# A change to a kernel

A Trainium2 kernel in raw Bass. Each change is traced through the code before it is run; then its result is given, and at the end why.

## The inputs

From the reference program:

~~~python
kernel_name = 'mk_xattn_ffn_d1_seqx_r8_90b915'
~~~

The reference program's inputs, by name, type and shape:

~~~text
x: float32 [2, 512, 128]
ctx_1024: float32 [2, 77, 128]
L0_xattn_Wq: float32 [128, 128]
L0_xattn_bq: float32 [128]
L0_xattn_Wk: float32 [128, 128]
L0_xattn_bk: float32 [128]
L0_xattn_Wv: float32 [128, 128]
L0_xattn_bv: float32 [128]
L0_xattn_Wo: float32 [128, 128]
L0_xattn_bo: float32 [128]
L0_ffn_switch_w: float32 [128, 8]
L0_ffn_switch_b: float32 [8]
L0_ffn_w1: float32 [8, 128, 512]
L0_ffn_b1: float32 [8, 512]
L0_ffn_w2: float32 [8, 512, 128]
L0_ffn_b2: float32 [8, 128]
~~~

## The kernel

This version passes the check below.

~~~python
from contextlib import ExitStack
import numpy as np
import concourse.bass as bass
from concourse import mybir
P = 128
B, S, D = 2, 512, 128
SK = 77
H, DH = 16, 8
E, F = 8, 512
NTOK = B * S
C = NTOK // P
CB = S // P
G = 4
GD = D // G
HG = H // G
KT = 3
KR = -(-HG * SK // KT)
KC = KT * KR
FC = F // P
NX = C - 1
NT = E + NX
W1, W2 = 0, F
WB = 2 * F
WCOLS = 2 * F + FC
MEAN, RSTD, PROB, TOK = D, D + 1, D + 2, D + 3
ROW = D + 4
EPS = 1e-5
IDENT, UPPER, ONES = 0, P, 2 * P
SEL_HI = 3 * P
SEL_LO = SEL_HI + G * P
VMASK = SEL_LO + G * P
KMASK = VMASK + KT * P
DESC = KMASK + HG
TRI = DESC + E
THRESH = TRI + E * E
JUMP = THRESH + NX
BASE = JUMP + E
TILE_NO = BASE + E
NCONST = TILE_NO + NX
def constants():
    t = np.zeros((P, NCONST), np.float32)
    p = np.arange(P)
    t[:, IDENT:IDENT + P] = np.eye(P)
    t[:, UPPER:UPPER + P] = p[:, None] < p[None, :]
    t[:, ONES:ONES + P] = 1
    for g in range(G):
        for m in range(P):
            at = SEL_HI if m < 2 * GD else SEL_LO
            t[g * GD + m % GD, at + g * P + m] = 1
    for k in range(KT):
        for r in range(KR):
            key = k * KR + r
            if key < HG * SK:
                t[r, VMASK + k * P:VMASK + (k + 1) * P] = (p % GD) // DH == key // SK
    for h in range(HG):
        t[:, KMASK + h] = (p % GD) // DH == h
    e = np.arange(E)
    t[:, DESC:DESC + E] = E - e
    t[:, TRI:TRI + E * E] = (e[None, :] < e[:, None]).reshape(-1)
    t[:, THRESH:THRESH + NX] = P * (1 + np.arange(NX))
    t[:, JUMP:JUMP + E] = (E - 1) * P - P * e
    t[:, BASE:BASE + E] = P * e
    t[:, TILE_NO:TILE_NO + NX] = np.arange(NX)
    return t
def build_program(nc, x, wk4, ctx_t, bk4, w_qvo, rows_1, const, weights, b2, out):
    F32, F32R, BF16, I32 = mybir.dt.float32, mybir.dt.float32r, mybir.dt.bfloat16, mybir.dt.int32
    ALU, ACT, AX = mybir.AluOpType, mybir.ActivationFunctionType, mybir.AxisListType.X
    ctx = ExitStack()
    with ctx:
        def sb(name, shape, dt=F32):
            return ctx.enter_context(nc.sbuf_tensor(name, shape, dt))
        def sem(name):
            return ctx.enter_context(nc.semaphore(name))
        x_sb = sb("x_sb", [P, C, D])
        cst = sb("cst", [P, NCONST])
        wk_sb = sb("wk_sb", [P, D])
        wkrep = sb("wkrep", [P, G, 4, GD])
        bk_sb = sb("bk_sb", [P, G + 1])
        ctx_sb = sb("ctx_sb", [P, B, SK])
        ctxrep = sb("ctxrep", [P, B, KC])
        wq_sb = sb("wq_sb", [P, 3 * D + E])
        brow = sb("brow", [P, 2 * D + E])
        bvm = sb("bvm", [KR, KT, P])
        sel = sb("sel", [P, 2 * G * P], F32R)
        tri_bf = sb("tri_bf", [P, 2 * P], BF16)
        half = sb("half", [P, C])
        stats = sb("stats", [P, C, 6])
        ln1 = sb("ln1", [P, C, 2])
        var_eps = sb("var_eps", [P, C])
        rstd1 = sb("rstd1", [P, C])
        xn = sb("xn", [P, C, D])
        xnT = sb("xnT", [P, B, S])
        q_part = sb("q_part", [P, B, 2, S], F32R)
        q_stack = sb("q_stack", [P, B, G, S], F32R)
        kf = sb("kf", [P, 2, 2 * B * SK])
        kpart = sb("kpart", [P, G, B * SK], F32R)
        kblk = sb("kblk", [P, B, G, KC], F32R)
        vtmp = sb("vtmp", [KR, B, KT * P])
        vblk = sb("vblk", [KR, B, KT, P])
        shared = sb("shared", [P, B * KT * G * S])
        probs = shared[0:KR, :].rearrange("p (b t g s) -> p b t g s", b=B, t=KT, g=G)
        attT = sb("attT", [P, B, S])
        rows = sb("rows", [P, C, ROW])
        xn2T = xnT
        logit = sb("logit", [P, C, E])
        lmax = sb("lmax", [P, C])
        lsub = sb("lsub", [P, C, E])
        lexp = sb("lexp", [P, C, E])
        lsum = sb("lsum", [P, C])
        eq = sb("eq", [P, C, E])
        first = sb("first", [P, C])
        chosen = sb("chosen", [P, C, E], BF16)
        over = sb("over", [P, E, NX])
        extra = sb("extra", [P, E])
        before = sb("before", [P, E, E])
        opened = sb("opened", [P, E])
        jump = sb("jump", [P, E])
        slot8 = sb("slot8", [P, C, E])
        slot = sb("slot", [P, C], I32)
        upto = sb("upto", [1, E])
        cmp_t = sb("cmp_t", [1, NX, E])
        owner_f = sb("owner_f", [1, NX])
        owner = sb("owner", [1, NX], I32)
        blank = sb("blank", [P, ROW])
        w_sb = sb("w_sb", [P, NT, WCOLS])
        hT = shared[:, NT * (ROW + 3 * D + P):NT * (ROW + 3 * D + P) + 3 * F].rearrange("p (i n) -> p i n", i=3)
        b2_sb = sb("b2_sb", [P, NT, D])
        srow, sxn, sxnT, y_sb, o_sb = (
            shared[:, NT * at:NT * (at + n)].rearrange("p (i n) -> p i n", i=NT)
            for at, n in ((0, ROW), (ROW, D), (ROW + D, P), (ROW + D + P, D), (ROW + 2 * D + P, D)))
        pair = [ctx.enter_context(nc.psum_tensor(f"pair{i}", [P, 2, 512], F32)) for i in range(2)]
        bank = [ctx.enter_context(nc.psum_tensor(f"bank{i}", [P, 512], F32)) for i in range(4)]
        k_ps, v_ps = pair[0], pair[1]
        xT_ps = [bank[0], bank[1]]
        q_ps = bank[2]
        stack_ps = [bank[0], bank[3]]
        att_ps = [bank[1], bank[2]]
        y_ps = [bank[0], bank[3]]
        x2T_ps = [bank[1], bank[2]]
        logit_ps = [bank[0], bank[3]]
        rank_ps = pair[0][:, 0, 0:C * E]
        count_ps = pair[0][:, 0, C * E:C * E + E]
        h_ps = [pair[1][:, 0, :], pair[1][:, 1, :]]
        t_ps = [bank[0], bank[1]]
        f_ps = [bank[2], bank[3]]
        slots_dram = nc.dram_tensor("slots_dram", (NT * P, ROW), F32).ap()
        x_in = [sem(f"x_in{b}") for b in range(B)]
        kv_in, qo_in, cst_in, brow_in = sem("kv_in"), sem("qo_in"), sem("cst_in"), sem("brow_in")
        w_in, wx_in, b2_in = sem("w_in"), sem("wx_in"), sem("b2_in")
        blank_ok, blanked, sent, srow_in, stored = (sem("blank_ok"), sem("blanked"), sem("sent"),
                                                    [sem(f"srow_in{i}") for i in range(3)], sem("stored"))
        pool_step, dve_step, act_step = sem("pool_step"), sem("dve_step"), sem("act_step")
        half_ok = sem("half_ok")
        wkrep_ok, ctxrep_ok, bvm_ok, tri_ok, sel_ok = (sem("wkrep_ok"), sem("ctxrep_ok"), sem("bvm_ok"),
                                                       sem("tri_ok"), sem("sel_ok"))
        aggr_ok, rstd_ok, xn_ok, xT_ok, xT_copied = (sem("aggr_ok"), sem("rstd_ok"), sem("xn_ok"),
                                                     sem("xT_ok"), sem("xT_copied"))
        xb_ok, tok_ok = sem("xb_ok"), sem("tok_ok")
        k_ok, k_read, kblk_ok, v_ok, v_read, vblk_ok = (sem("k_ok"), sem("k_read"), sem("kblk_ok"),
                                                        sem("v_ok"), sem("v_read"), sem("vblk_ok"))
        q_ok, qhi_ok, qlo_ok, stack_ok, stacked = (sem("q_ok"), sem("qhi_ok"), sem("qlo_ok"),
                                                   sem("stack_ok"), sem("stacked"))
        score_ok, prob_ok, att_ok, att_copied = sem("score_ok"), sem("prob_ok"), sem("att_ok"), sem("att_copied")
        y_ok, x1_ok, aggr2_ok, rstd2_ok, xn2_ok = (sem("y_ok"), sem("x1_ok"), sem("aggr2_ok"),
                                                   sem("rstd2_ok"), sem("xn2_ok"))
        x2T_ok, x2T_copied, logit_ok, lsub_ok, lexp_ok = (sem("x2T_ok"), sem("x2T_copied"), sem("logit_ok"),
                                                          sem("lsub_ok"), sem("lexp_ok"))
        logit_read, chosen_ok, rank_ok, slot_ok, owner_ok, prob_row_ok = (
            sem("logit_read"), sem("chosen_ok"), sem("rank_ok"), sem("slot_ok"), sem("owner_ok"), sem("prob_row_ok"))
        sxn_ok, sT_ok, sT_copied, h_ok, gelu_ok, f_ok, f_read, o_ok = (
            sem("sxn_ok"), sem("sT_ok"), sem("sT_copied"), sem("h_ok"), sem("gelu_ok"), sem("f_ok"),
            sem("f_read"), sem("o_ok"))
        units = [(b, t, pr) for b in range(B) for t in range(KT) for pr in range(2)]
        srow_parts = [(0, 1), (1, 4), (4, NT)]
        block = ctx.enter_context(nc.Block())
        @block.sync
        def _(sp):
            xv = x.rearrange("(c p) d -> p c d", p=P)
            sp.dma_start(x_sb[:, 0:CB, :], xv[:, 0:CB, :]).then_inc(x_in[0], 16)
            sp.dma_start(x_sb[:, CB:C, :], xv[:, CB:C, :]).then_inc(x_in[1], 16)
            sp.dma_start(wq_sb[:], w_qvo).then_inc(qo_in, 16)
            sp.dma_start(brow[:], rows_1.to_broadcast([P, 2 * D + E])).then_inc(brow_in, 16)
            sp.wait_ge(blank_ok, 2)
            for i in range(NT):
                sp.dma_start(slots_dram[i * P:(i + 1) * P, :], blank[:]).then_inc(blanked, 16)
            for e in range(E):
                sp.dma_start(w_sb[:, e, :], weights[e]).then_inc(w_in, 16)
            sp.dma_start(b2_sb[:, 0:E, :], b2.rearrange("e d -> (e d)").unsqueeze(0).to_broadcast([P, E * D])
                         .rearrange("p (e d) -> p e d", e=E)).then_inc(b2_in, 16)
            sp.wait_ge(owner_ok, 1)
            for i in range(NX):
                e = sp.value_load(owner[0:1, i:i + 1], min_val=0, max_val=E - 1)
                sp.dma_start(w_sb[:, E + i, :], weights[bass.ds(e, 1)].rearrange("e p n -> p (e n)")).then_inc(wx_in, 16)
                sp.dma_start(b2_sb[:, E + i, :], b2[bass.ds(e, 1)].to_broadcast([P, D])).then_inc(wx_in, 16)
            sp.wait_ge(sent, 16 * C)
            for i, (a, z) in enumerate(srow_parts):
                sp.dma_start(srow[:, a:z, :], slots_dram[a * P:z * P, :].rearrange("(n p) r -> p n r", p=P)
                             ).then_inc(srow_in[i], 16)
        @block.gpsimd
        def _(pool):
            gp = nc.gpsimd
            gp.memset(half[:], -0.5).then_inc(half_ok, 1)
            gp.memset(blank[:], 0.0).then_inc(blank_ok, 1)
            pool.wait_ge(blank_ok, 1)
            gp.memset(blank[:, TOK:TOK + 1].bitcast(I32), NTOK).then_inc(blank_ok, 1)
            gp.iota(rows[:, :, TOK:TOK + 1].bitcast(I32).rearrange("p c o -> p (c o)"), pattern=[[P, C]], base=0,
                    channel_multiplier=1).then_inc(tok_ok, 1)
            pool.wait_ge(kv_in, 48)
            gp.tensor_copy(wkrep[:], wk_sb[:].rearrange("p (g d) -> p g d", g=G).unsqueeze(2).to_broadcast([P, G, 4, GD])
                           ).then_inc(wkrep_ok, 1)
            for b in range(B):
                gp.tensor_copy(ctxrep[:, b, 0:HG * SK].rearrange("p (h k) -> p h k", h=HG),
                               ctx_sb[:, b, :].unsqueeze(1).to_broadcast([P, HG, SK])).then_inc(ctxrep_ok, 1)
            gp.memset(ctxrep[:, :, HG * SK:KC], 0.0).then_inc(ctxrep_ok, 1)
            for b in range(B):
                cs = slice(b * CB, (b + 1) * CB)
                pool.wait_ge(aggr_ok, b + 1)
                gp.tensor_scalar(var_eps[:, cs], ln1[:, cs, 1], EPS, None, ALU.add).then_inc(pool_step, 1)
                pool.wait_ge(pool_step, b + 1)
                if b == 0:
                    pool.wait_ge(half_ok, 1)
                gp.tensor_tensor(rstd1[:, cs], var_eps[:, cs], half[:, cs], ALU.pow).then_inc(rstd_ok, 1)
            gp.memset(kblk[:, :, :, HG * SK:KC].bitcast(F32), 0.0).then_inc(kblk_ok, 1)
            pool.wait_ge(brow_in, 16)
            pool.wait_ge(cst_in, 16)
            gp.tensor_tensor(bvm[:], cst[0:KR, VMASK:VMASK + KT * P].rearrange("p (t n) -> p t n", t=KT),
                             brow[0:KR, 0:D].unsqueeze(1).to_broadcast([KR, KT, P]), ALU.mult).then_inc(bvm_ok, 1)
            gp.tensor_copy(tri_bf[:], cst[:, UPPER:UPPER + 2 * P]).then_inc(tri_ok, 1)
            for b in range(B):
                cs = slice(b * CB, (b + 1) * CB)
                pool.wait_ge(xn_ok, C)
                gp.tensor_tensor(x_sb[:, cs, :], x_sb[:, cs, :], brow[:, D:2 * D].unsqueeze(1).to_broadcast([P, CB, D]),
                                 ALU.add).then_inc(xb_ok, 1)
            for b in range(B):
                cs = slice(b * CB, (b + 1) * CB)
                pool.wait_ge(aggr2_ok, b + 1)
                gp.tensor_scalar(var_eps[:, cs], rows[:, cs, RSTD], EPS, None, ALU.add).then_inc(pool_step, 1)
                pool.wait_ge(pool_step, B + b + 1)
                gp.tensor_tensor(rows[:, cs, RSTD], var_eps[:, cs], half[:, cs], ALU.pow).then_inc(rstd2_ok, 1)
            pool.wait_ge(blanked, 16 * NT)
            pool.wait_ge(slot_ok, 1)
            pool.wait_ge(prob_row_ok, 1)
            pool.wait_ge(tok_ok, 1)
            for c in range(C):
                gp.indirect_dma_start(slots_dram, bass.IndirectOffsetOnAxis(ap=slot[:, c:c + 1], axis=0),
                                      rows[:, c, :], None, bounds_check=NT * P - 1, oob_is_err=False).then_inc(sent, 16)
            for i in range(NT):
                pool.wait_ge(o_ok, i + 1)
                gp.indirect_dma_start(out, bass.IndirectOffsetOnAxis(ap=srow[:, i, TOK:TOK + 1].bitcast(I32), axis=0),
                                      o_sb[:, i, :], None, bounds_check=NTOK - 1, oob_is_err=False).then_inc(stored, 16)
            pool.wait_ge(stored, 16 * NT)
        @block.vector
        def _(dve):
            v = nc.vector
            steps = [0]
            def done(ins):
                steps[0] += 1
                ins.then_inc(dve_step, 1)
                dve.wait_ge(dve_step, steps[0])
            def moments(src, dst, ready):
                for c in range(src[0], src[1]):
                    ins = v.bn_stats(stats[:, c, :], src[2][:, c, 0:D])
                done(ins)
                for c in range(src[0], src[1]):
                    ins = v.bn_aggr(dst[:, c, :], stats[:, c, :])
                ins.then_inc(ready, 1)
            for b in range(B):
                dve.wait_ge(x_in[b], 16)
                moments((b * CB, (b + 1) * CB, x_sb), ln1, aggr_ok)
            dve.wait_ge(k_ok, 1)
            dve.wait_ge(cst_in, 16)
            done(v.tensor_tensor(kf[:].rearrange("p a (g k) -> p a g k", g=2),
                                 k_ps[:, :, 0:2 * B * SK].rearrange("p a (g k) -> p a g k", g=2),
                                 bk_sb[:, 0:G].rearrange("p (a g) -> p a g", a=2).unsqueeze(3).to_broadcast([P, 2, 2, B * SK]),
                                 ALU.add))
            kfg = kf[:].rearrange("p a (g k) -> p (a g) k", g=2)
            done(v.tensor_copy(kpart[:], kfg))
            for quad in (1, 3):
                qs = slice(quad * GD, (quad + 1) * GD)
                ins = v.tensor_tensor(kpart[qs], kfg[qs], kpart[qs].bitcast(F32), ALU.subtract)
            done(ins)
            kb = kpart[:].rearrange("p g (b k) -> p b g k", b=B).bitcast(F32)
            for h in range(HG):
                for b in range(B):
                    v.tensor_scalar(kblk[:, b, :, h * SK:(h + 1) * SK], kb[:, b], cst[:, KMASK + h:KMASK + h + 1], None,
                                    ALU.mult).then_inc(kblk_ok, 1)
            for b in range(B):
                dve.wait_ge(rstd_ok, b + 1)
                for c in range(b * CB, (b + 1) * CB):
                    v.tensor_scalar(xn[:, c, :], x_sb[:, c, :], ln1[:, c, 0:1], rstd1[:, c:c + 1],
                                    ALU.subtract, ALU.mult).then_inc(xn_ok, 1)
                if b == 0:
                    v.tensor_copy(sel[:], cst[:, SEL_HI:SEL_HI + 2 * G * P]).then_inc(sel_ok, 1)
            def split_low(b):
                dve.wait_ge(qhi_ok, b + 1)
                v.scalar_tensor_tensor(q_part[:, b, 1, :], q_ps[:], bk_sb[:, G:G + 1], q_part[:, b, 0, :].bitcast(F32),
                                       ALU.add, ALU.subtract).then_inc(qlo_ok, 1)
            def copy_stack(n):
                dve.wait_ge(stack_ok, n + 1)
                v.tensor_copy(q_stack[:, n // G, n % G, :], stack_ps[n % 2][:]).then_inc(stacked, 1)
            split_low(0)
            for n in range(G):
                copy_stack(n)
            dve.wait_ge(v_ok, 1)
            dve.wait_ge(bvm_ok, 1)
            for b in range(B):
                ins = v.tensor_tensor(vtmp[:, b, :], v_ps[0:KR, b, 0:KT * P], cst[0:KR, VMASK:VMASK + KT * P], ALU.mult)
                ins.then_inc(v_read, 1)
            dve.wait_ge(v_read, B)
            for b in range(B):
                v.tensor_tensor(vblk[:, b].rearrange("p t n -> p (t n)"), vtmp[:, b, :],
                                bvm[:].rearrange("p t n -> p (t n)"), ALU.add).then_inc(vblk_ok, 1)
            split_low(1)
            for n in range(G, 2 * G):
                copy_stack(n)
            for b in range(B):
                dve.wait_ge(att_ok, b + 1)
                v.tensor_copy(attT[:, b, :], att_ps[b][:]).then_inc(att_copied, 1)
                cs = slice(b * CB, (b + 1) * CB)
                dve.wait_ge(y_ok, b + 1)
                dve.wait_ge(xb_ok, b + 1)
                ins = v.tensor_tensor(rows[:, cs, 0:D], y_ps[b][:].rearrange("p (c d) -> p c d", c=CB), x_sb[:, cs, :], ALU.add)
                ins.then_inc(x1_ok, 1)
                dve.wait_ge(x1_ok, b + 1)
                moments((b * CB, (b + 1) * CB, rows), rows[:, :, MEAN:RSTD + 1], aggr2_ok)
                dve.wait_ge(rstd2_ok, b + 1)
                for c in range(b * CB, (b + 1) * CB):
                    v.tensor_scalar(xn[:, c, :], rows[:, c, 0:D], rows[:, c, MEAN:MEAN + 1], rows[:, c, RSTD:RSTD + 1],
                                    ALU.subtract, ALU.mult).then_inc(xn2_ok, 1)
                dve.wait_ge(x2T_ok, b + 1)
                v.tensor_copy(xn2T[:, b, :], x2T_ps[b][:]).then_inc(x2T_copied, 1)
                dve.wait_ge(logit_ok, b + 1)
                v.tensor_tensor(logit[:, cs, :], logit_ps[b][:, 0:CB * E].rearrange("p (c e) -> p c e", c=CB),
                                brow[:, 2 * D:2 * D + E].unsqueeze(1).to_broadcast([P, CB, E]), ALU.add).then_inc(logit_read, 1)
            dve.wait_ge(logit_read, B)
            bc = [P, C, E]
            done(v.tensor_reduce(lmax[:], logit[:], AX, ALU.max))
            v.tensor_tensor(lsub[:], logit[:], lmax[:].unsqueeze(2).to_broadcast(bc), ALU.subtract).then_inc(lsub_ok, 1)
            done(v.tensor_tensor(eq[:], logit[:], lmax[:].unsqueeze(2).to_broadcast(bc), ALU.is_equal))
            done(v.tensor_tensor(eq[:], eq[:], cst[:, DESC:DESC + E].unsqueeze(1).to_broadcast(bc), ALU.mult))
            done(v.tensor_reduce(first[:], eq[:], AX, ALU.max))
            v.tensor_tensor(chosen[:], eq[:], first[:].unsqueeze(2).to_broadcast(bc), ALU.is_equal).then_inc(chosen_ok, 1)
            dve.wait_ge(lexp_ok, 1)
            done(v.tensor_reduce(lsum[:], lexp[:], AX, ALU.add))
            v.reciprocal(rows[:, :, PROB], lsum[:]).then_inc(prob_row_ok, 1)
            dve.wait_ge(rank_ok, 1)
            done(v.tensor_tensor(over[:], count_ps.unsqueeze(2).to_broadcast([P, E, NX]),
                                 cst[:, THRESH:THRESH + NX].unsqueeze(1).to_broadcast([P, E, NX]), ALU.is_gt))
            done(v.tensor_reduce(extra[:], over[:], AX, ALU.add))
            done(v.tensor_tensor(before[:], extra[:].unsqueeze(1).to_broadcast([P, E, E]),
                                 cst[:, TRI:TRI + E * E].rearrange("p (e f) -> p e f", e=E), ALU.mult))
            done(v.tensor_reduce(opened[:], before[:], AX, ALU.add))
            done(v.scalar_tensor_tensor(jump[:], opened[:], float(P), cst[:, JUMP:JUMP + E], ALU.mult, ALU.add))
            rk = rank_ps.rearrange("p (c e) -> p c e", c=C)
            done(v.scalar_tensor_tensor(slot8[:], rk, P - 0.5, jump[:].unsqueeze(1).to_broadcast(bc), ALU.is_gt, ALU.mult))
            done(v.tensor_tensor(slot8[:], rk, slot8[:], ALU.add))
            done(v.tensor_tensor(slot8[:], slot8[:], cst[:, BASE:BASE + E].unsqueeze(1).to_broadcast(bc), ALU.add))
            done(v.tensor_tensor(slot8[:], slot8[:], chosen[:], ALU.mult))
            done(v.tensor_reduce(lmax[:], slot8[:], AX, ALU.add))
            v.tensor_copy(slot[:], lmax[:]).then_inc(slot_ok, 1)
            done(v.tensor_tensor(upto[:], opened[0:1, :], extra[0:1, :], ALU.add))
            done(v.tensor_tensor(cmp_t[:], upto[:].unsqueeze(1).to_broadcast([1, NX, E]),
                                 cst[0:1, TILE_NO:TILE_NO + NX].unsqueeze(2).to_broadcast([1, NX, E]), ALU.is_le))
            done(v.tensor_reduce(owner_f[:], cmp_t[:], AX, ALU.add))
            v.tensor_scalar(owner[:], owner_f[:], float(E - 1), None, ALU.min).then_inc(owner_ok, 1)
            def normalise(i):
                for n, (a, z) in enumerate(srow_parts):
                    if i == a:
                        dve.wait_ge(srow_in[n], 16)
                v.tensor_scalar(sxn[:, i, :], srow[:, i, 0:D], srow[:, i, MEAN:MEAN + 1], srow[:, i, RSTD:RSTD + 1],
                                ALU.subtract, ALU.mult).then_inc(sxn_ok, 1)
            def copy_T(i):
                dve.wait_ge(sT_ok, i + 1)
                v.tensor_copy(sxnT[:, i, :], t_ps[i % 2][:, 0:P]).then_inc(sT_copied, 1)
            def finish(i):
                dve.wait_ge(f_ok, i + 1)
                if i == 0:
                    dve.wait_ge(b2_in, 16)
                if i == E:
                    dve.wait_ge(wx_in, 32 * NX)
                v.tensor_tensor(y_sb[:, i, :], f_ps[i % 2][:, 0:D], b2_sb[:, i, :], ALU.add).then_inc(f_read, 1)
                dve.wait_ge(f_read, i + 1)
                v.scalar_tensor_tensor(o_sb[:, i, :], y_sb[:, i, :], srow[:, i, PROB:PROB + 1], srow[:, i, 0:D],
                                       ALU.mult, ALU.add).then_inc(o_ok, 1)
            normalise(0)
            copy_T(0)
            normalise(1)
            for i in range(NT):
                if i + 2 < NT:
                    normalise(i + 2)
                if i + 1 < NT:
                    copy_T(i + 1)
                finish(i)
        @block.scalar
        def _(act):
            a = nc.scalar
            act.dma_start(ctx_sb[:], ctx_t).then_inc(kv_in, 16)
            act.dma_start(wk_sb[:], wk4).then_inc(kv_in, 16)
            act.dma_start(bk_sb[:], bk4).then_inc(kv_in, 16)
            act.dma_start(cst[:], const).then_inc(cst_in, 16)
            def copy_xT(b):
                act.wait_ge(xT_ok, b + 1)
                a.copy(xnT[:, b, :], xT_ps[b][:]).then_inc(xT_copied, 1)
            def split_high(b):
                act.wait_ge(q_ok, b + 1)
                if b == 0:
                    act.wait_ge(kv_in, 48)
                a.activation(q_part[:, b, 0, :], q_ps[:], ACT.Identity, bias=bk_sb[:, G:G + 1]).then_inc(qhi_ok, 1)
            def sigmoid(n):
                b, t, pr = units[n]
                act.wait_ge(score_ok, n + 1)
                a.activation(probs[:, b, t, 2 * pr:2 * pr + 2, :], pair[n % 2][0:KR, :, :], ACT.Sigmoid,
                             scale=float(DH) ** -0.5).then_inc(prob_ok, 1)
            copy_xT(0)
            split_high(0)
            for n in range(len(units)):
                if n == 1:
                    copy_xT(1)
                if n == 2:
                    split_high(1)
                sigmoid(n)
            act.wait_ge(lsub_ok, 1)
            a.activation(lexp[:], lsub[:], ACT.Exp).then_inc(lexp_ok, 1)
            for i in range(NT):
                act.wait_ge(h_ok, i + 1)
                if i >= 3:
                    act.wait_ge(f_ok, i - 2)
                if i == E:
                    act.wait_ge(wx_in, 32 * NX)
                for k in range(FC):
                    a.activation(hT[:, i % 3, k * P:(k + 1) * P], h_ps[i % 2][:, k * P:(k + 1) * P], ACT.Gelu_apprx_tanh,
                                 bias=w_sb[:, i, WB + k:WB + k + 1]).then_inc(gelu_ok, 1)
        @block.tensor
        def _(pe):
            mm, tr = nc.tensor.matmul, nc.tensor.transpose
            ident = cst[:, IDENT:IDENT + P]
            def transpose_x(b):
                for c in range(CB):
                    pe.wait_ge(xn_ok, b * CB + c + 1)
                    ins = tr(xT_ps[b][:, c * P:(c + 1) * P], xn[:, b * CB + c, :], ident)
                ins.then_inc(xT_ok, 1)
            def project_q(b):
                pe.wait_ge(xT_copied, b + 1)
                if b:
                    pe.wait_ge(qlo_ok, b)
                mm(q_ps[:], wq_sb[:, 0:D], xnT[:, b, :], start=True, stop=True).then_inc(q_ok, 1)
            def stack_q(n):
                b, g = n // G, n % G
                if g == 0:
                    pe.wait_ge(qlo_ok, b + 1)
                if n == 0:
                    pe.wait_ge(sel_ok, 1)
                if n >= 2:
                    pe.wait_ge(stacked, n - 1)
                mm(stack_ps[n % 2][:], sel[:, g * P:(g + 1) * P], q_part[:, b, 0, :], start=True, stop=False)
                mm(stack_ps[n % 2][:], sel[:, (G + g) * P:(G + g + 1) * P], q_part[:, b, 1, :], start=False,
                   stop=True).then_inc(stack_ok, 1)
            def score(n):
                b, t, pr = units[n]
                if n == 0:
                    pe.wait_ge(kblk_ok, 1 + HG * B)
                if n == 1:
                    pe.wait_ge(v_read, B)
                if n >= 2:
                    pe.wait_ge(prob_ok, n - 1)
                for j in range(2):
                    g = 2 * pr + j
                    if t == 0:
                        pe.wait_ge(stacked, b * G + g + 1)
                    ins = mm(pair[n % 2][0:KR, j, :], kblk[:, b, g, t * KR:(t + 1) * KR], q_stack[:, b, g, :],
                             start=True, stop=True)
                ins.then_inc(score_ok, 1)
            def attend(b, t):
                pe.wait_ge(prob_ok, 2 * (b * KT + t + 1))
                if t == 0:
                    pe.wait_ge(vblk_ok, B)
                    pe.wait_ge([xT_copied, qlo_ok][b], B)
                for g in range(G):
                    ins = mm(att_ps[b][g * GD:(g + 1) * GD, :], vblk[:, b, t, g * GD:(g + 1) * GD],
                             probs[:, b, t, g, :], start=(t == 0), stop=(t == KT - 1))
                if t == KT - 1:
                    ins.then_inc(att_ok, 1)
            def project_out(b):
                pe.wait_ge(att_copied, b + 1)
                pe.wait_ge(stacked, 2 * G)
                if b:
                    pe.wait_ge(logit_read, 0 + b)
                for c in range(CB):
                    ins = mm(y_ps[b][:, c * D:(c + 1) * D], attT[:, b, c * P:(c + 1) * P], wq_sb[:, 2 * D:3 * D],
                             start=True, stop=True)
                ins.then_inc(y_ok, 1)
            def transpose_x2(b):
                for c in range(CB):
                    pe.wait_ge(xn2_ok, b * CB + c + 1)
                    ins = tr(x2T_ps[b][:, c * P:(c + 1) * P], xn[:, b * CB + c, :], ident)
                ins.then_inc(x2T_ok, 1)
            def router(b):
                pe.wait_ge(x2T_copied, b + 1)
                pe.wait_ge(x1_ok, b + 1)
                for c in range(CB):
                    ins = mm(logit_ps[b][:, c * E:(c + 1) * E], xn2T[:, b, c * P:(c + 1) * P], wq_sb[:, 3 * D:3 * D + E],
                             start=True, stop=True)
                ins.then_inc(logit_ok, 1)
            pe.wait_ge(kv_in, 48)
            pe.wait_ge(wkrep_ok, 1)
            for g in range(G):
                ins = mm(k_ps[:, g // 2, (g % 2) * B * SK:(g % 2 + 1) * B * SK], wkrep[:, g].rearrange("p r d -> p (r d)"),
                         ctx_sb[:].rearrange("p b k -> p (b k)"), start=True, stop=True)
            ins.then_inc(k_ok, 1)
            pe.wait_ge(ctxrep_ok, B + 1)
            pe.wait_ge(qo_in, 16)
            for b in range(B):
                for t in range(KT):
                    ins = mm(v_ps[0:KR, b, t * P:(t + 1) * P], ctxrep[:, b, t * KR:(t + 1) * KR], wq_sb[:, D:2 * D],
                             start=True, stop=True)
            ins.then_inc(v_ok, 1)
            pe.wait_ge(cst_in, 16)
            transpose_x(0)
            project_q(0)
            transpose_x(1)
            stack_q(0)
            stack_q(1)
            score(0)
            stack_q(2)
            stack_q(3)
            score(1)
            project_q(1)
            score(2)
            attend(0, 0)
            stack_q(4)
            stack_q(5)
            score(3)
            stack_q(6)
            stack_q(7)
            score(4)
            attend(0, 1)
            score(5)
            score(6)
            attend(0, 2)
            score(7)
            project_out(0)
            score(8)
            attend(1, 0)
            score(9)
            transpose_x2(0)
            score(10)
            attend(1, 1)
            router(0)
            score(11)
            attend(1, 2)
            project_out(1)
            transpose_x2(1)
            router(1)
            pe.wait_ge(chosen_ok, 1)
            pe.wait_ge(tri_ok, 1)
            pe.wait_ge(prob_ok, len(units))
            ch = chosen[:].rearrange("p c e -> p (c e)")
            mm(rank_ps, tri_bf[:, 0:P], ch, start=True, stop=False, skip_group_check=True)
            for s in range(1, C):
                mm(pair[0][:, 0, s * E:C * E], tri_bf[:, P:2 * P], ch[:, 0:(C - s) * E], start=False, stop=(s == C - 1),
                   skip_group_check=True)
            for c in range(C):
                ins = mm(count_ps, tri_bf[:, P:2 * P], ch[:, c * E:(c + 1) * E], start=False, stop=(c == C - 1),
                         skip_group_check=True)
            ins.then_inc(rank_ok, 1)
            def transpose_slots(i):
                pe.wait_ge(sxn_ok, i + 1)
                if i >= 2:
                    pe.wait_ge(sT_copied, i - 1)
                tr(t_ps[i % 2][:, 0:P], sxn[:, i, :], ident).then_inc(sT_ok, 1)
            def up(i):
                pe.wait_ge(sT_copied, i + 1)
                if i == 0:
                    pe.wait_ge(w_in, 16 * E)
                if i == E:
                    pe.wait_ge(wx_in, 32 * NX)
                if i >= 2:
                    pe.wait_ge(gelu_ok, FC * (i - 1))
                for k in range(FC):
                    ins = mm(h_ps[i % 2][:, k * P:(k + 1) * P], w_sb[:, i, W1 + k * P:W1 + (k + 1) * P], sxnT[:, i, :],
                             start=True, stop=True)
                ins.then_inc(h_ok, 1)
            def down(i):
                if i >= 2:
                    pe.wait_ge(f_read, i - 1)
                for k in range(FC):
                    pe.wait_ge(gelu_ok, FC * i + k + 1)
                    ins = mm(f_ps[i % 2][:, 0:D], hT[:, i % 3, k * P:(k + 1) * P], w_sb[:, i, W2 + k * D:W2 + (k + 1) * D],
                             start=(k == 0), stop=(k == FC - 1))
                ins.then_inc(f_ok, 1)
            transpose_slots(0)
            for i in range(NT):
                if i + 1 < NT:
                    transpose_slots(i + 1)
                up(i)
                if i >= 1:
                    down(i - 1)
            down(NT - 1)
def kernel(x, ctx_1024, L0_xattn_Wq, L0_xattn_bq, L0_xattn_Wk, L0_xattn_bk, L0_xattn_Wv, L0_xattn_bv, L0_xattn_Wo,
           L0_xattn_bo, L0_ffn_switch_w, L0_ffn_switch_b, L0_ffn_w1, L0_ffn_b1, L0_ffn_w2, L0_ffn_b2):
    import concourse.bacc as bacc
    from concourse.bass_utils import run_bass_kernel_spmd
    a = np.asarray
    cat = np.concatenate
    w1, w2, b1 = a(L0_ffn_w1), a(L0_ffn_w2), a(L0_ffn_b1)
    arrays = {
        "tokens": a(x).reshape(NTOK, D),
        "wkT": a(L0_xattn_Wk).T,
        "ctxT": a(ctx_1024).reshape(B * SK, D).T.reshape(D, B, SK),
        "bias_kq": cat([np.tile(a(L0_xattn_bk).reshape(G, 1, GD), (1, 4, 1)).reshape(G, P).T,
                        a(L0_xattn_bq).reshape(D, 1)], axis=1),
        "w_qvo": cat([a(L0_xattn_Wq).T, a(L0_xattn_Wv).T, a(L0_xattn_Wo).T, a(L0_ffn_switch_w)], axis=1),
        "bias_row": cat([a(L0_xattn_bv), a(L0_xattn_bo), a(L0_ffn_switch_b)]).reshape(1, 2 * D + E),
        "const": constants(),
        "weights": cat([w1, w2.reshape(E, FC, P, D).transpose(0, 2, 1, 3).reshape(E, P, F),
                        b1.reshape(E, FC, P).transpose(0, 2, 1)], axis=2),
        "b2": a(L0_ffn_b2),
    }
    arrays = {k: np.ascontiguousarray(v) for k, v in arrays.items()}
    nc = bacc.Bacc("TRN2", target_bir_lowering=False, num_devices=1)
    aps = [nc.dram_tensor(k, v.shape, mybir.dt.from_np(v.dtype), kind="ExternalInput").ap() for k, v in arrays.items()]
    out = nc.dram_tensor("result", (NTOK, D), mybir.dt.float32, kind="ExternalOutput").ap()
    build_program(nc, *aps, out)
    r = run_bass_kernel_spmd(nc, [arrays], core_ids=[0])
    return r.results[0]["result"].reshape(B, S, D)
~~~

## The check

Each version is built for the chip and then run in the instruction-level simulator with its race detector on. The run must end, and the outputs must be finite and agree with the reference within bounds. A version can fail by a data race, a semaphore race, a deadlock, NaN or inf, wrong values, a read of memory that it has not written, or a refusal by the build. The simulator fills memory that was never written with NaN and refuses most reads of bytes that still belong to an earlier tile. The race detector takes semaphore waits and drains, with what follows from them, as order. Queue order serves between TensorE's matmuls and transposes, except in the row-tile case below; on another engine it does not order a compute instruction's write after an earlier compute instruction's read, whatever the distance. It also counts as data races, when nothing orders them, two engines on one PSUM bank and 32-partition quadrant, reads included; two matmuls from different row tiles of one tiling mode into one bank and quadrant; and two Pool instructions in which different Q7 cores both read or both write the same 16 partitions, the cores being counted from each operand's start partition. A wait on an engine's compute instruction covers its earlier compute instructions. Most reads of SBUF or PSUM bytes last written under another tensor's name are refused, padding included.

## Change 1, to the kernel above

~~~diff
--- before.py
+++ after.py
@@ -25,6 +25,7 @@
 MEAN, RSTD, PROB, TOK = D, D + 1, D + 2, D + 3
 ROW = D + 4
 EPS = 1e-5
+AHEAD = 3
 IDENT, UPPER, ONES = 0, P, 2 * P
 SEL_HI = 3 * P
 SEL_LO = SEL_HI + G * P
@@ -187,15 +188,15 @@
                 sp.dma_start(w_sb[:, e, :], weights[e]).then_inc(w_in, 16)
             sp.dma_start(b2_sb[:, 0:E, :], b2.rearrange("e d -> (e d)").unsqueeze(0).to_broadcast([P, E * D])
                          .rearrange("p (e d) -> p e d", e=E)).then_inc(b2_in, 16)
+            sp.wait_ge(sent, 16 * C)
+            for i, (a, z) in enumerate(srow_parts):
+                sp.dma_start(srow[:, a:z, :], slots_dram[a * P:z * P, :].rearrange("(n p) r -> p n r", p=P)
+                             ).then_inc(srow_in[i], 16)
             sp.wait_ge(owner_ok, 1)
             for i in range(NX):
                 e = sp.value_load(owner[0:1, i:i + 1], min_val=0, max_val=E - 1)
                 sp.dma_start(w_sb[:, E + i, :], weights[bass.ds(e, 1)].rearrange("e p n -> p (e n)")).then_inc(wx_in, 16)
                 sp.dma_start(b2_sb[:, E + i, :], b2[bass.ds(e, 1)].to_broadcast([P, D])).then_inc(wx_in, 16)
-            sp.wait_ge(sent, 16 * C)
-            for i, (a, z) in enumerate(srow_parts):
-                sp.dma_start(srow[:, a:z, :], slots_dram[a * P:z * P, :].rearrange("(n p) r -> p n r", p=P)
-                             ).then_inc(srow_in[i], 16)
         @block.gpsimd
         def _(pool):
             gp = nc.gpsimd
@@ -383,13 +384,14 @@
                 v.scalar_tensor_tensor(o_sb[:, i, :], y_sb[:, i, :], srow[:, i, PROB:PROB + 1], srow[:, i, 0:D],
                                        ALU.mult, ALU.add).then_inc(o_ok, 1)
             normalise(0)
-            copy_T(0)
-            normalise(1)
+            for i in range(AHEAD):
+                copy_T(i)
+                normalise(i + 1)
             for i in range(NT):
-                if i + 2 < NT:
-                    normalise(i + 2)
-                if i + 1 < NT:
-                    copy_T(i + 1)
+                if i + AHEAD < NT:
+                    copy_T(i + AHEAD)
+                if i + AHEAD + 1 < NT:
+                    normalise(i + AHEAD + 1)
                 finish(i)
         @block.scalar
         def _(act):
@@ -588,11 +590,12 @@
                     ins = mm(f_ps[i % 2][:, 0:D], hT[:, i % 3, k * P:(k + 1) * P], w_sb[:, i, W2 + k * D:W2 + (k + 1) * D],
                              start=(k == 0), stop=(k == FC - 1))
                 ins.then_inc(f_ok, 1)
-            transpose_slots(0)
+            for i in range(AHEAD):
+                transpose_slots(i)
             for i in range(NT):
-                if i + 1 < NT:
-                    transpose_slots(i + 1)
                 up(i)
+                if i + AHEAD < NT:
+                    transpose_slots(i + AHEAD)
                 if i >= 1:
                     down(i - 1)
             down(NT - 1)
~~~

### Trace

1. The hunks, in order.
 - Constants: `AHEAD = 3` is added; no buffer is touched.
 - SP queue: the `sent` wait and the three `srow` loads (`slots_dram` into `shared`, semaphores `srow_in[0..2]`) move ahead of the `owner_ok` wait and the 14 `wx_in` loads into `w_sb` and `b2_sb`.
 - DVE tail: the prologue becomes `normalise(0)`, then `copy_T(i)`, `normalise(i + 1)` for i = 0..2. The loop body becomes `copy_T(i+3)`, `normalise(i+4)`, `finish(i)`. It touches `sxn`, `sxnT`, `t_ps`, `sxn_ok`, `sT_copied`.
 - PE tail: three `transpose_slots` come first. The body becomes `up(i)`, `transpose_slots(i+3)`, `down(i-1)`. It touches `t_ps` (bank0, bank1), `sT_ok`, `h_ps`, `f_ps`.

2. `AHEAD` is a module name that no other definition uses, and the closures read it as a plain integer. NT = 8 + 7 = 15, so the prologue's indices 0..3 exist. Nothing is allocated.

3. SP order: can SP block for ever at `sp.wait_ge(sent, 16 * C)`, that is 128? Pool issues the eight scatters after `blanked` at 240, `slot_ok`, `prob_row_ok` and `tok_ok`. The 15 blanking DMAs are issued earlier on SP. `slot_ok` and `prob_row_ok` come from DVE, whose path to them uses `rank_ok`, `lexp_ok` and the attention stages, none of which needs the moved `wx_in` loads. DVE then goes on to `owner_ok` with no wait on SP. So SP passes both waits in the new order.

4. The `srow` loads formerly also stood behind `owner_ok`. Which ordering did that give? They overwrite `shared` columns 0 to 15*132 = 1980, where `probs` lived. Its readers are the PE matmuls of `attend`, and its writer is ACT in `sigmoid`. Before the rank matmuls PE does `pe.wait_ge(prob_ok, len(units))`, and every `attend` precedes them on PE. `rank_ok` is incremented by the last count matmul, DVE waits for it before its `over` chain, `slot_ok` follows, and Pool waits for `slot_ok` before issuing the scatters that raise `sent`. The chain from the last `probs` access to the `srow` write therefore passes through `sent` alone; `owner_ok` contributed nothing needed here.

5. Does the DRAM read see finished rows? Each scatter adds 16, and 128 is the full total, so all eight have landed. The Trainium skill's DMA page states that only the complete increment shows that the data has landed and that queue order does not replace this wait. The blank fill lies under the scatters through Pool's `blanked` wait. Every row of `slots_dram` was written, so unfilled slots hold blanks.

6. The `owner` reads still sit after `sp.wait_ge(owner_ok, 1)`. Users of tiles 8..14 are `up(8)`, ACT at i = 8 and `finish(8)`, each waiting for `wx_in` at 32*7 = 224. That is the sum of 14 DMAs, so no partial count serves. Those waits were not edited.

7. DVE and PE prologue by hand.
 - `normalise(0)` waits for `srow_in[0]` and raises `sxn_ok` to 1; PE transposes 0 into bank0, `sT_ok` 1; `copy_T(0)` raises `sT_copied` to 1.
 - `normalise(1)` waits for `srow_in[1]`, `sxn_ok` 2; transpose 1 goes to bank1; `copy_T(1)`, `sT_copied` 2.
 - `normalise(2)`, `sxn_ok` 3; transpose 2 needs `sxn_ok` 3 and `sT_copied` 1, and writes bank0; `copy_T(2)`, `sT_copied` 3; `normalise(3)`, `sxn_ok` 4.
 All of these are met.

8. First loop trips. DVE trip 0 waits in `copy_T(3)` for `sT_ok` 4. PE first runs `up(0)`: `sT_copied` 1 and `w_in` 128 hold. Then `transpose_slots(3)` needs `sxn_ok` 4 and `sT_copied` 2, both held. DVE copies (`sT_copied` 4), `normalise(4)` waits for `srow_in[2]` and gives `sxn_ok` 5, and `finish(0)` waits for `f_ok` 1. PE trip 1 runs `up(1)` with `sT_copied` 2, `transpose_slots(4)` with `sxn_ok` 5 and `sT_copied` 3, then `down(0)` with `gelu_ok` 1..4. `f_ok` reaches 1, and `finish(0)` goes.

9. Is there a cycle in the general trip? `finish(i)` needs `down(i)`, which PE places after `up(i+1)` and `transpose_slots(i+4)`. That transpose needs `sxn_ok` i+5, given by `normalise(i+4)`, which DVE issues just before `finish(i)`; and `sT_copied` i+3, given by `copy_T(i+2)`, issued earlier still. At i = 6: `transpose_slots(10)` needs `sxn_ok` 11 from `normalise(10)` in the same DVE trip. Had `normalise` stood after `finish`, this would stall; it stands before it. `copy_T(i+3)` needs the transpose in PE trip i, after `up(i)` and before `down(i-1)`. `up(i)` needs `gelu_ok` 4(i-1), from ACT on tile i-2, whose slot wait is `f_ok` i-4. That is met long before.

10. PE `up(8)` waits for `wx_in`, whose loads are queued behind `sent`, the `srow` issues and `owner_ok`. Steps 3 and 6 show these progress, so none waits on PE tile work.

11. Last trips: DVE i = 10 runs `copy_T(13)`, `normalise(14)`; i = 11 runs `copy_T(14)` and skips `normalise(15)`. PE i = 11 runs `transpose_slots(14)`. Totals are 15 for each of `sxn_ok`, `sT_ok` and `sT_copied`, with no index outside 0..14. `finish(14)` takes `down(14)`.

12. Can three transposes ahead collide in two banks? Transpose i reuses bank i % 2 and waits for `sT_copied` i-1, which is copy i-2, the previous reader of that bank. While `copy_T(i-1)` reads the other bank, PE writes this one. The PSUM page forbids TensorE and VectorE on one bank and quadrant together; the retained `if i >= 2` wait keeps them apart. The banks' earlier readers (`x2T_ps[0]`, the logit and `y_ps` reads) are DVE instructions behind `chosen_ok`, which PE has waited for.

13. Does running further ahead overwrite a live SBUF buffer? `sxn`, `sxnT`, `srow`, `y_sb` and `o_sb` are indexed by full i, with 15 slots each, ending at column 9660; `hT` takes 9660..11196 of 12288. Only `hT` rotates, and ACT's `f_ok` i-2 wait is unchanged. `up(i)` still waits for `sT_copied` i+1, and `h_ps` and `f_ps` keep `gelu_ok` and `f_read`.

14. No fault was found. The riskiest new access is the earlier `srow` load over old `probs` bytes, closed by `sp.wait_ge(sent, 16 * C)` through `slot_ok` and `rank_ok`. Next comes the deeper transpose run, closed by `pe.wait_ge(sT_copied, i - 1)`. The arithmetic per tile is the same, so the forecast is a pass.

Verdict before the run: it passes the check (chance of passing: 95 in 100).

### Result

The version passed the check.

## Why change 1 passed

A near version deadlocked:

~~~text
DeadlockException: Deadlock detected!
simulate(): machine quiescent with 9 timeline(s) still parked — deadlock:
  Core 0: DVE waits for PE, PE waits for DVE.
  Core 0: DVE is stuck at I-530 (EventSemaphore, just before kernel.py:382): f_ok (Sem168) is 0 and must be >= 1. PE I-986 (Matmult, kernel.py:589) would add 1, but comes 5 instructions after I-977, where PE is stuck; 14 more instructions would add to it.
  Core 0: PE is stuck at I-977 (EventSemaphore, just before kernel.py:571): sxn_ok (Sem163) is 4 and must be >= 5. DVE I-535 (TensorScalarPtr, kernel.py:371) would add 1, but comes 3 instructions after I-530, where DVE is stuck; 10 more instructions would add to it.
[cut]
~~~

From that version to this one:

~~~diff
--- before.py
+++ after.py
@@ -384,12 +384,13 @@
                 v.scalar_tensor_tensor(o_sb[:, i, :], y_sb[:, i, :], srow[:, i, PROB:PROB + 1], srow[:, i, 0:D],
                                        ALU.mult, ALU.add).then_inc(o_ok, 1)
-            for i in range(AHEAD):
-                normalise(i)
+            normalise(0)
             for i in range(AHEAD):
                 copy_T(i)
+                normalise(i + 1)
             for i in range(NT):
                 if i + AHEAD < NT:
-                    normalise(i + AHEAD)
                     copy_T(i + AHEAD)
+                if i + AHEAD + 1 < NT:
+                    normalise(i + AHEAD + 1)
                 finish(i)
         @block.scalar
~~~

The order could most easily have broken between DVE's `finish(i)` and PE's transposes. PE places `down(i)` after `transpose_slots(i + AHEAD + 1)`, so `f_ok` for tile i needs `sxn_ok` at i + 5. DVE must therefore have issued `normalise(i + 4)` before it blocks in `finish(i)`. The line that does this is `normalise(i + AHEAD + 1)`, ahead of `finish(i)`, with the prologue already one normalisation further on.

The near version issued only `normalise(i + AHEAD)` before `finish(i)`. Its message names the cycle: DVE is stuck on `f_ok` "is 0 and must be >= 1" (`finish(0)`), and PE on `sxn_ok` "is 4 and must be >= 5" (`transpose_slots(4)`, in PE's trip 1 before `down(0)`). The instruction that would add the fifth `sxn_ok` "comes 3 instructions after" DVE's wait: it is `normalise(4)`, held behind `finish(0)`.

The deciding rule comes from the code and the message: each engine stops in program order at an unmet wait. The two versions differ only in the lines that move `normalise` one tile earlier.

The replaced kernel looked one transpose ahead and normalised through i + 2 before `finish(i)`; its `down(i)` needed only `transpose_slots(i + 2)`, whose `sxn_ok` at i + 3 that supplied, so no cycle arose there.

On a chip. No chip run of this version is shown, and a pass in the simulator leaves that open.

The trace in hindsight. The forecast was right, and step 9 decided it: it placed `down(i)` after `transpose_slots(i+4)` and found `sxn_ok` i + 5 supplied before `finish(i)`. It also foresaw the stall if `normalise` stood later.

Step 12 is false where it says the banks' earlier readers "are DVE instructions". ACT's `copy_xT` also reads bank0 and bank1, through `xT_ps`. `pe.wait_ge(xT_copied, b + 1)` and the `xT_copied` wait in `attend` order those reads, so its conclusion stands.

The pass agrees with steps 3 and 4, on the moved `srow` loads. No step rested on left-out lines.

To carry over. When a producer engine's look-ahead is deepened, write down which transposes precede `down(i)` in PE's order, and check that DVE issues every normalisation they need before it blocks in `finish(i)`.
